# A change to a kernel

A Trainium2 kernel in raw Bass. Each change is traced through the code before it is run; then its result is given, and at the end why.

## The inputs

The reference program's inputs, by name, type and shape:

~~~text
L0_attn_x: float32 [2, 2048, 256]
L0_attn_w_qkv: float32 [256, 16, 192]
L0_attn_b_qkv: float32 [16, 192]
L0_attn_w_out: float32 [16, 64, 256]
L0_attn_b_out: float32 [256]
L0_ffn_w1_w: float32 [1024, 256]
L0_ffn_w1_s: float32 [1024]
L0_ffn_w2_w: float32 [1024, 256]
L0_ffn_w2_s: float32 [1024]
L0_ffn_h1_w: float32 [1024, 1024]
L0_ffn_h1_s: float32 [1024]
L0_ffn_h2_w: float32 [1024, 1024]
L0_ffn_h2_s: float32 [1024]
L0_ffn_w3_w: float32 [256, 1024]
L0_ffn_w3_s: float32 [256]
~~~

## The kernel

This version passes the check below. Parts that the changes do not touch are left out, as marked.

~~~python
from contextlib import ExitStack
import concourse.bass as bass
from concourse import mybir
# ... lines 4 to 9 stand in the diff
B, S, DM, H, DH = 2, 2048, 256, 16, 64
KD = DM // P
NT = S // P
PAIRS = H // 2
PAIR_COLS = 2 * 3 * DH
QK_COLS = 2 * 2 * DH
HALF = DH // 2
Q_SCALE = -1.0 / float(3 * DH) ** 0.5
BANK = 512
NEG_MASK = 1.0e12
ORDER = [t for g in range(NT // 4) for t in (NT - 2 - 2 * g, NT - 1 - 2 * g, 2 * g, 2 * g + 1)]
AHEAD = 3
TILES = 2 * NT
GROUPS = TILES // 2
HEAD_OF = [j // NT for j in range(TILES)]
TILE_OF = [ORDER[j % NT] for j in range(TILES)]
D_HID = 1024
MT = D_HID // P
TOK = 1024
CHUNKS = B * S // TOK
TT = TOK // P
EPS = 1e-5
PIECE = 512
PIECES = 3
def hold(eng, passed):
    eng.sem_inc(passed, 1)
def s_chunks(j):
    width = P * (TILE_OF[j] + 1)
    return [(c, min(BANK, width - c)) for c in range(0, width, BANK)]
# ... lines 39 to 43 left out
def attention(nc, ins, attn_dram, lo_max):
    ctx = ExitStack()
    with ctx:
        def sb(name, shape, dt=F32):
            return ctx.enter_context(nc.sbuf_tensor(name, shape, dt))
        def sem(name):
            return ctx.enter_context(nc.semaphore(name))
# ... lines 51 to 76 left out
        ident = sb("ident", [P, P])
# ... lines 78 to 86 left out
        at = 3 * PAIR_COLS
# ... lines 88 to 98 left out
        ps_t = ctx.enter_context(nc.psum_tensor("ps_t", [P, 3, BANK], F32))
# ... lines 100 to 103 left out
        x_loaded = sem("x_loaded")
# ... lines 105 to 136 left out
        sp_passed, pool_passed, dve_passed, pe_passed = (sem(f"{e}_passed") for e in ("sp", "pool", "dve", "pe"))
# ... lines 138 to 143 left out
        def _(sp):
            for dst, src in ((ident, "ident"), (fold, "fold"), (cos, "cos"), (sin, "sin"),
                             (rel, "rel"), (mask, "mask"), (slopes, "slopes")):
                sp.dma_start(dst[:], ins[src]).then_inc(consts_loaded, 16)
            def load_piece(b, p, r):
                sp.dma_start(piece, ins["slabs"][3 * p + 2 + r, :, bass.ds(b * PIECE, PIECE)]) \
                    .then_inc(piece_loaded, 16)
            def load_w(pair):
                sp.dma_start(w_raw[:], ins["w_qkv"][pair]).then_inc(w_loaded, 16)
                sp.dma_start(b_raw[0:1, :], ins["b_qkv"][pair]).then_inc(w_loaded, 16)
                sp.dma_start(b_raw[32:33, :], ins["b_qkv"][pair]).then_inc(w_loaded, 16)
            sp.wait_ge(ones_ready, 1)
            load_w(0)
            with sp.Fori(0, B) as b:
                sp.dma_start(long_rows[:, :, :], ins["x_t"][b]).then_inc(x_loaded, 16)
                with sp.Fori(0, PAIRS) as p:
                    it = b * PAIRS + p
                    sp.wait_ge(w_split, it + 1)
                    load_piece(b, p, 0)
                    for q in range(GROUPS):
                        if q in (1, 3):
                            sp.wait_ge(piece_split, (it * PIECES + q // 2 + 1) * 2)
                            load_piece(b, p, q // 2 + 1)
                        if q == 5:
                            sp.wait_ge(piece_split, (it + 1) * PIECES * 2)
                            load_w(p + 1)
# ... lines 170 to 176 stand in the diff
                    hold(sp, sp_passed)
            for par in range(2):
                sp.wait_ge(stored[par], 16 * (B * PAIRS * GROUPS // 2 + 1))
            sp.wait_ge(w_loaded, 48 * (B * PAIRS + 1))
            sp.wait_ge(piece_loaded, 16 * B * PAIRS * PIECES)
        @block.gpsimd
        def _(pool):
            pool.memset(b_raw[:], 0.0)
            pool.memset(b_st[:].bitcast(F32), 0.0)
            pool.memset(ones[:].bitcast(F32), 0.0)
            pool.drain()
            pool.memset(ones[0:1, :].bitcast(F32), 1.0)
            pool.drain()
            pool.memset(ones[32:33, :].bitcast(F32), 1.0).then_inc(ones_ready, 1)
            def split_w(lots):
                pool.wait_ge(w_loaded, lots * 48)
                hold(pool, pool_passed)
# ... lines 194 to 197 left out
                pool.tensor_tensor(w_lo[:], w_raw[:], w_hi[:].bitcast(F32), ALU.subtract).then_inc(w_hi_ready, 1)
                pool.wait_ge(w_hi_ready, lots * 2)
                pool.tensor_tensor(b_st[32:33, :], b_raw[32:33, :], b_hi[32:33, :].bitcast(F32),
                                   ALU.subtract).then_inc(w_split, 1)
                pool.wait_ge(w_split, lots)
                hold(pool, pool_passed)
            def split_piece(it, r):
                n = it * PIECES + r
# ... lines 206 to 208 left out
                hold(pool, pool_passed)
                pool.tensor_copy(piece_hi, piece).then_inc(piece_split, 1)
                pool.wait_ge(piece_split, n * 2 + 1)
                pool.tensor_tensor(piece_lo, piece, piece_hi.bitcast(F32), ALU.subtract).then_inc(piece_split, 1)
# ... lines 213 to 215 left out
            with pool.Fori(0, B * PAIRS) as it:
                for t in range(NT):
# ... lines 218 to 224 left out
                    for r in range(2):
                        sin_t = sin[:, t, r * HALF:(r + 1) * HALF].rearrange("p (a d) -> p a d", a=1)
                        out = by_sin[:, t % 2, :].rearrange("p (h r d) -> p h r d", h=4, r=2)[:, :, r, :]
                        last = pool.tensor_tensor(out, src[:, :, 1 - r, :],
                                                  sin_t.to_broadcast([P, 4, HALF]), ALU.mult)
                    last.then_inc(rope_mul, 1)
                pool.wait_ge(proj_done, (it + 1) * NT)
                hold(pool, pool_passed)
                for q in range(GROUPS):
# ... lines 234 to 237 left out
                    hi, lo = pt_of(q)
                    pool.memset(hi[:, last_key, 0:P].bitcast(F32), 0.0)
                    pool.memset(lo[:, last_key, 0:P].bitcast(F32), 0.0).then_inc(pt_zeroed, 1)
                    if q in (1, 2, 4):
                        split_piece(it, q // 2)
                    if q == 7:
                        pool.wait_ge(piece_done, (it + 1) * PIECES)
                        split_w(it + 2)
        @block.scalar
        def _(act):
            act.wait_ge(consts_loaded, 16 * n_consts)
            def build_bias(it, head, lo, hi):
                act.activation(bias_t[:, lo:hi], rel[:, lo:hi], ACT.Copy,
                               scale=slopes[:, bass.ds(it * 2 + head, 1)]).then_inc(bias_built, 1)
            act.preload_act_table(ACT.Exp)
            with act.Fori(0, B * PAIRS, PAIRS) as b0:
                act.wait_ge(x_loaded, b0 * 2 + 16)
                act.activation(x_hi[:], long_rows[:, :, :], ACT.Copy).then_inc(x_hi_ready, PAIRS)
                with act.Fori(b0, b0 + PAIRS) as it:
                    for step in range(NT + 2):
                        t = step
                        if t < NT:
                            act.wait_ge(proj_done, it * NT + t + 1)
                            if t == 0:
                                act.wait_ge(x_lo_ready, b0 + PAIRS)
# ... lines 263 to 268 left out
                            act.activation(v_st[:, :, t, 0:DH],
                                           proj[:, t % 3, QK_COLS:PAIR_COLS].rearrange("p (h d) -> p h d", h=2),
                                           ACT.Copy).then_inc(v_hi_ready, 1)
# ... lines 272 to 319 left out
        def _(dve):
# ... lines 321 to 323 left out
            with dve.Fori(0, B * PAIRS, PAIRS) as b0:
# ... lines 325 to 327 left out
                with dve.Fori(b0, b0 + PAIRS) as it:
# ... lines 329 to 404 left out
                    for j in range(TILES + 3):
# ... lines 406 to 413 left out
                        if j in (4, 8, 12):
# ... lines 415 to 417 left out
                            dve.tensor_reduce(lo_max[:, bass.ds(n, 1)], piece_lo.bitcast(F32),
                                              mybir.AxisListType.X, ALU.max,
                                              apply_absolute_value=True).then_inc(piece_done, 1)
        @block.tensor
        def _(pe):
            pe.wait_ge(consts_loaded, 16 * n_consts)
            pe.wait_ge(ones_ready, 1)
            with pe.Fori(0, B * PAIRS, PAIRS) as b0:
                pe.wait_ge(x_hi_ready, b0 + PAIRS)
                pe.wait_ge(x_lo_ready, b0 + PAIRS)
                hold(pe, pe_passed)
                with pe.Fori(b0, b0 + PAIRS) as it:
                    pe.wait_ge(w_split, it + 1)
                    for step in range(NT + 2):
                        t = step
                        if t < NT:
# ... lines 434 to 443 left out
                            last.then_inc(proj_done, 1)
                        t = step - 2
                        if t >= 0:
# ... lines 447 to 452 left out
                            last.then_inc(qk_turned, 1)
                    def score(j, chunks):
                        head, rows = HEAD_OF[j], slice(TILE_OF[j] * P, (TILE_OF[j] + 1) * P)
# ... lines 456 to 466 left out
                    def turn(j, c):
                        k0, n = t_chunks(j)[c]
# ... lines 469 to 473 left out
                        for k in range(n):
                            last = pe.transpose(ps_t[:, i % 3, k * P:(k + 1) * P],
                                                rows_of(j)[:, (k0 + k) * P:(k0 + k + 1) * P], ident[:])
                        last.then_inc(pt_turned, 1)
                    def weigh(q, half, quarter):
                        keys = TILE_OF[2 * q] + 2
                        head = HEAD_OF[2 * q]
                        hi, lo = pt_of(q)
# ... lines 482 to 486 left out
                        first = half * keys // 2
                        for k in range(first + quarter * keys // 8, first + (quarter + 1) * keys // 8):
                            for part in (hi, lo):
                                last = pe.matmul(ps_v[:, q % 2, :], v_st[:, head, k, :], part[:, k, :],
                                                 start=k == 0 and part is hi, stop=k == keys - 1 and part is lo)
                                if k == keys - 1 and part is lo:
                                    last.then_inc(pv_done, 1)
                    def add_parts(q):
                        pe.wait_ge(o_copied, it * GROUPS + q + 1)
                        for r in range(2):
                            last = pe.matmul(ps_n[:, q % 2, r * DH:(r + 1) * DH], o_sb[:, q % 2, r * P:(r + 1) * P],
                                             fold[:], start=True, stop=True)
                        last.then_inc(folded, 1)
# ... lines 500 to 509 left out
                            if r == 1 and j >= 4 and j % 2 == 0:
                                add_parts((j - 4) // 2)
                            if j + AHEAD < TILES:
                                score(j + AHEAD, range(r, r + 1))
                        if 2 <= j < TILES + 2:
                            for r in range(4):
                                weigh((j - 2) // 2, j % 2, r)
                    pe.wait_ge(biased, (it + 1) * S_ALL)
                    pe.wait_ge(pt_lo_ready, (it + 1) * T_ALL)
                    pe.wait_ge(normed, (it + 1) * GROUPS)
# ... lines 520 to 525 stand in the diff
    ctx = ExitStack()
    with ctx:
        def sb(name, shape, dt=F32):
# ... lines 529 to 538 stand in the diff
        ha_hi = sb("ha_hi", [P, MT, TOK], F32R)
        ha_lo = sb("ha_lo", [P, MT, TOK], F32R)
        hb_hi = sb("hb_hi", [P, MT, TOK], F32R)
        hb_lo = sb("hb_lo", [P, MT, TOK], F32R)
        silu = sb("silu", [P, 2, BANK])
        hid = sb("hid", [P, 2, BANK])
        ident = sb("ident_f", [P, P])
        s_hid = sb("s_hid", [P, 4, MT])
        b_out = sb("b_out", [P, DM])
        s_down = sb("s_down", [P, DM])
        eps = sb("eps", [P, 1])
        stats = sb("stats", [P, TT, 6])
        moments = sb("moments", [P, TT, 2])
        std = sb("std", [P, TT])
        rstd = sb("rstd", [P, TT])
# ... lines 554 to 571 stand in the diff
        acc_done = sem("acc_done")
        step_done = sem("step_done")
        var_ready = sem("var_ready")
        std_ready = sem("std_ready")
        y_ready = sem("y_ready")
        y_turned = sem("y_turned")
        y_hi_ready = sem("y_hi_ready")
        y_lo_ready = sem("y_lo_ready")
        up_done = sem("up_done")
        silu_ready = sem("silu_ready")
        gated = sem("gated")
        up_hi_ready = sem("up_hi_ready")
        up_lo_ready = sem("up_lo_ready")
        hid_done = sem("hid_done")
        gelu_ready = sem("gelu_ready")
# ... lines 587 to 605 stand in the diff
            sp.dma_start(ident[:], ins["ident"]).then_inc(consts_loaded, 16)
# ... lines 607 to 855 stand in the diff
            pe.wait_ge(flag_step, 4)
            with_lo = pe.value_load(rows_with_lo[0:1, 0:1])
            with pe.If(with_lo > 0):
                with pe.Fori(0, CHUNKS) as c:
                    chunk(c, True)
            with pe.If(with_lo < 1):
# ... lines 862 to 868 stand in the diff
def _constants():
    import numpy as np
    pos = np.arange(S, dtype=np.float32)
    inv_freq = (1.0 / np.float32(10000.0) ** (np.arange(0, DH, 2, dtype=np.float32) / np.float32(DH))).astype(np.float32)
    freqs = np.outer(pos, inv_freq).astype(np.float32)
    rows = lambda a: np.ascontiguousarray(a.reshape(NT, P, -1).transpose(1, 0, 2)).astype(np.float32)
    start = 2.0 ** (-8.0 / H)
    slope = np.array([start ** (h + 1) for h in range(H)], np.float32) * np.float32(8.0)
    slopes = np.zeros(48, np.float32)
    slopes[0:2 * H] = np.tile(slope, 2)
    dist = np.arange(P)[:, None] - (np.arange(S)[None, :] - (S - P))
    return {
        "ident": np.eye(P, dtype=np.float32),
        "fold": np.concatenate([np.eye(DH, dtype=np.float32)] * 2),
        "cos": rows(np.cos(freqs)),
        "sin": rows(np.concatenate([-np.sin(freqs), np.sin(freqs)], axis=1)),
# ... lines 885 to 888 left out
def kernel(L0_attn_x, L0_attn_w_qkv, L0_attn_b_qkv, L0_attn_w_out, L0_attn_b_out, L0_ffn_w1_w, L0_ffn_w1_s,
# ... lines 890 to 895 left out
    def by_pair(w):
        w = w.reshape(w.shape[0], PAIRS, 2, 3, DH).transpose(1, 0, 3, 2, 4).reshape(PAIRS, w.shape[0], PAIR_COLS)
        return np.concatenate([w, w[0:1]])
    w_qkv = by_pair(a(L0_attn_w_qkv)).reshape(PAIRS + 1, KD, P, PAIR_COLS).transpose(0, 2, 1, 3)
    rows_k = lambda w: w.reshape(2, 4, P, DM).transpose(0, 2, 1, 3).reshape(2, P, SLAB)
# ... lines 901 to 903 left out
    slabs = np.concatenate([
# ... lines 905 to 908 left out
    slabs = np.concatenate([slabs, slabs[-2:]])
# ... lines 910 to 921 left out
    feed, ins = {}, {}
    for name, v in arrays.items():
        feed[f"in_{name}"] = c(v)
        ins[name] = nc.dram_tensor(f"in_{name}", v.shape, mybir.dt.from_np(v.dtype), kind="ExternalInput").ap()
    out = nc.dram_tensor("out_rows", (B, S, DM), F32, kind="ExternalOutput").ap()
    program(nc, ins, out)
    return run_bass_kernel_spmd(nc, [feed], core_ids=[0]).results[0]["out_rows"]
~~~

## The check

Each version is built for the chip and then run in the instruction-level simulator with its race detector on. The run must end, and the outputs must be finite and agree with the reference within bounds. A version can fail by a data race, a semaphore race, a deadlock, NaN or inf, wrong values, a read of memory that it has not written, or a refusal by the build. The simulator fills memory that was never written with NaN and refuses most reads of bytes that still belong to an earlier tile. The race detector takes semaphore waits and drains, with what follows from them, as order. Queue order serves between TensorE's matmuls and transposes, except in the row-tile case below; on another engine it does not order a compute instruction's write after an earlier compute instruction's read, whatever the distance. It also counts as data races, when nothing orders them, two engines on one PSUM bank and 32-partition quadrant, reads included; two matmuls from different row tiles of one tiling mode into one bank and quadrant; and two Pool instructions in which different Q7 cores both read or both write the same 16 partitions, the cores being counted from each operand's start partition. A wait on an engine's compute instruction covers its earlier compute instructions. Most reads of SBUF or PSUM bytes last written under another tensor's name are refused, padding included.

## Change 1, to the kernel above

~~~diff
--- before.py
+++ after.py
@@ -4,6 +4,7 @@
 F32 = mybir.dt.float32
 F32R = mybir.dt.float32r
 F16 = mybir.dt.float16
+I32 = mybir.dt.int32
 ALU = mybir.AluOpType
 ACT = mybir.ActivationFunctionType
 P = 128
@@ -170,7 +171,7 @@
                         sp.wait_ge(normed, it * GROUPS + q + 1)
                         hold(sp, sp_passed)
                         first = TILE_OF[2 * q]
-                        dst = attn_dram[b, first:first + 2, :, 2 * p + HEAD_OF[2 * q], :]
+                        dst = attn_dram[bass.ds(b * NT + first, 2), :, 2 * p + HEAD_OF[2 * q], :]
                         sp.dma_start(dst.rearrange("t p d -> p t d"), o_nat[:, q % 2, :, :]) \
                             .then_inc(stored[q % 2], 16)
                     sp.wait_ge(pt_turned, (it + 1) * T_ALL)
@@ -520,6 +521,7 @@
                     hold(pe, pe_passed)
 SLABS = 2 + MT // 2 + 2 * MT + 2
 SLAB = 1024
+RING = 3
 SLAB_UP, SLAB_HID, SLAB_DOWN = 2, 2 + MT // 2, 2 + MT // 2 + 2 * MT
 HALVES = TOK // BANK
 def feed_forward(nc, ins, attn_dram, lo_max, out):
@@ -529,10 +531,9 @@
             return ctx.enter_context(nc.sbuf_tensor(name, shape, dt))
         def sem(name):
             return ctx.enter_context(nc.semaphore(name))
-        slab_raw = sb("slab_raw", [P, 2, SLAB])
-        slab_hi = sb("slab_hi", [P, 2, SLAB], F32R)
-        slab_lo = sb("slab_lo", [P, 2, SLAB], F32R)
-        attn = sb("attn", [P, 2, H * DH])
+        slab_raw = sb("slab_raw", [P, RING, SLAB])
+        slab_hi = sb("slab_hi", [P, RING, SLAB], F32R)
+        slab_lo = sb("slab_lo", [P, RING, SLAB], F32R)
         y_nat = sb("y_nat", [P, TT, DM])
         y_hi = sb("y_hi", [P, KD, TOK], F32R)
         y_lo = sb("y_lo", [P, KD, TOK], F32R)
@@ -554,18 +555,21 @@
         largest_lo = sb("largest_lo", [P, 1])
         has_lo = sb("has_lo", [P, 1])
         ones = sb("ones_f", [P, 1])
-        rows_with_lo = sb("rows_with_lo", [1, 1], mybir.dt.int32)
+        rows_with_lo = sb("rows_with_lo", [1, 1], I32)
+        attn = hb_lo[:].bitcast(F32)
+        at_hi, at_lo = hb_hi, ha_lo
         ps_m = ctx.enter_context(nc.psum_tensor("ps_m", [P, 4, BANK], F32))
         ps_acc = ctx.enter_context(nc.psum_tensor("ps_acc", [P, TT, DM], F32))
         consts_loaded = sem("f_consts_loaded")
         eps_ready = sem("eps_ready")
-        raw_loaded = [sem("raw_loaded_even"), sem("raw_loaded_odd")]
+        flag_step = sem("flag_step")
+        raw_loaded = [sem(f"raw_loaded_{i}") for i in range(RING)]
         slab_hi_ready = sem("slab_hi_ready")
         slab_ready = sem("slab_ready")
         slab_used = sem("slab_used")
-        x_loaded = sem("f_x_loaded")
-        attn_loaded = [sem("attn_loaded_even"), sem("attn_loaded_odd")]
+        x_loaded = [sem("f_x_loaded_a"), sem("f_x_loaded_b")]
         x_biased = sem("x_biased")
+        attn_loaded = [sem(f"attn_loaded_{i}") for i in range(TT // 2)]
         attn_turned = sem("attn_turned")
         attn_hi_ready = sem("attn_hi_ready")
         attn_lo_ready = sem("attn_lo_ready")
@@ -587,19 +591,27 @@
         hid_hi_ready = sem("hid_hi_ready")
         hid_lo_ready = sem("hid_lo_ready")
         out_ready = sem("out_ready")
-        out_stored = sem("out_stored")
-        flag_step = sem("flag_step")
-        sp_passed, pool_passed, dve_passed, pe_passed = (sem(f"f_{e}_passed") for e in ("sp", "pool", "dve", "pe"))
-        tokens = "(c t p) d -> c p t d"
-        x_rows = ins["x"].rearrange("b s d -> (b s) d").rearrange(tokens, t=TT, p=P)
-        out_rows = out.rearrange("b s d -> (b s) d").rearrange(tokens, t=TT, p=P)
-        attn_rows = attn_dram.rearrange("b t p h d -> (b t) p (h d)").rearrange("(c t) p d -> c t p d", t=TT)
+        out_stored = [sem("out_stored_a"), sem("out_stored_b")]
+        sp_passed, pool_passed, dve_passed = (sem(f"f_{e}_passed") for e in ("sp", "pool", "dve"))
+        HT = TT // 2
+        tokens = "(c g t p) d -> c g p t d"
+        x_rows = ins["x"].rearrange("b s d -> (b s) d").rearrange(tokens, g=2, t=HT, p=P)
+        out_rows = out.rearrange("b s d -> (b s) d").rearrange(tokens, g=2, t=HT, p=P)
+        attn_rows = attn_dram.rearrange("(c i t) p h d -> c i p t (h d)", i=TT // 2, t=2)
         UP_UNITS = MT * HALVES
         HID_UNITS = 2 * MT * HALVES
-        CHAIN = 3 * TT + 2 * (TT + 1)
+        CHAIN = (4 + 6) * (TT // 2) + 4
         n_consts = 4
+        def up_place(n):
+            return n // 4 * 2 + n % 2, n % 4 // 2
+        def up_units(m, half):
+            return m // 2 * 4 + half * 2 + m % 2 + 1
         def hid_place(n):
-            return n // UP_UNITS, n % UP_UNITS // HALVES, slice(n % HALVES * BANK, (n % HALVES + 1) * BANK)
+            return n // UP_UNITS, n % UP_UNITS // HALVES, n % HALVES
+        def half_cols(half):
+            return slice(half * BANK, (half + 1) * BANK)
+        def tile_cols(t):
+            return slice(t * P, (t + 1) * P)
         block = ctx.enter_context(nc.Block())
         @block.sync
         def _(sp):
@@ -607,249 +619,330 @@
             sp.dma_start(s_hid[:], ins["s_hid"]).then_inc(consts_loaded, 16)
             sp.dma_start(b_out[:], ins["b_out"].to_broadcast([P, DM])).then_inc(consts_loaded, 16)
             sp.dma_start(s_down[:], ins["s_down"].to_broadcast([P, DM])).then_inc(consts_loaded, 16)
-            for s in range(2):
+            for s in range(RING):
                 sp.dma_start(slab_raw[:, s, :], ins["slabs"][s]).then_inc(raw_loaded[s], 16)
             with sp.Fori(0, CHUNKS) as c:
-                sp.dma_start(y_nat[:], x_rows[c]).then_inc(x_loaded, 16)
+                for g in range(2):
+                    sp.dma_start(y_nat[:, g * HT:(g + 1) * HT, :], x_rows[c, g]).then_inc(x_loaded[g], 16)
                 for s in range(SLABS):
                     sp.wait_ge(slab_ready, c * SLABS + s + 1)
-                    sp.dma_start(slab_raw[:, s % 2, :], ins["slabs"][(s + 2) % SLABS]) \
-                        .then_inc(raw_loaded[s % 2], 16)
-                sp.wait_ge(out_ready, c * TT + TT)
-                sp.dma_start(out_rows[c], y_nat[:]).then_inc(out_stored, 16)
-                sp.wait_ge(out_stored, c * 16 + 16)
+                    sp.dma_start(slab_raw[:, s % RING, :], ins["slabs"][(s + RING) % SLABS]) \
+                        .then_inc(raw_loaded[s % RING], 16)
+                for g in range(2):
+                    sp.wait_ge(out_ready, c * TT + (g + 1) * HT)
+                    sp.dma_start(out_rows[c, g], y_nat[:, g * HT:(g + 1) * HT, :]).then_inc(out_stored[g], 16)
+                for g in range(2):
+                    sp.wait_ge(out_stored[g], c * 16 + 16)
                 hold(sp, sp_passed)
-            sp.wait_ge(out_stored, CHUNKS * 16)
-            for par in range(2):
-                sp.wait_ge(raw_loaded[par], 16 * (CHUNKS * SLABS // 2 + 1))
+            for g in range(2):
+                sp.wait_ge(out_stored[g], CHUNKS * 16)
+            for i in range(RING):
+                sp.wait_ge(raw_loaded[i], 16 * (CHUNKS * SLABS // RING + 1))
         @block.gpsimd
         def _(pool):
             pool.memset(eps[:], EPS).then_inc(eps_ready, 1)
             def split(s, loads, lots):
-                pool.wait_ge(raw_loaded[s % 2], loads * 16)
+                i = s % RING
+                pool.wait_ge(raw_loaded[i], loads * 16)
                 hold(pool, pool_passed)
-                pool.tensor_copy(slab_hi[:, s % 2, :], slab_raw[:, s % 2, :]).then_inc(slab_hi_ready, 1)
+                pool.tensor_copy(slab_hi[:, i, :], slab_raw[:, i, :]).then_inc(slab_hi_ready, 1)
                 pool.wait_ge(slab_hi_ready, lots)
-                pool.tensor_tensor(slab_lo[:, s % 2, :], slab_raw[:, s % 2, :],
-                                   slab_hi[:, s % 2, :].bitcast(F32), ALU.subtract).then_inc(slab_ready, 1)
-            split(0, 1, 1)
-            split(1, 1, 2)
+                pool.tensor_tensor(slab_lo[:, i, :], slab_raw[:, i, :],
+                                   slab_hi[:, i, :].bitcast(F32), ALU.subtract).then_inc(slab_ready, 1)
+            for s in range(RING):
+                split(s, 1, s + 1)
             pool.wait_ge(consts_loaded, 16 * n_consts)
             with pool.Fori(0, CHUNKS) as c:
-                pool.wait_ge(x_loaded, c * 16 + 16)
                 for t in range(TT):
-                    last = pool.tensor_tensor(y_nat[:, t, :], y_nat[:, t, :], b_out[:], ALU.add)
-                    last.then_inc(x_biased, 1)
+                    if t % HT == 0:
+                        pool.wait_ge(x_loaded[t // HT], c * 16 + 16)
+                    pool.tensor_tensor(y_nat[:, t, :], y_nat[:, t, :], b_out[:], ALU.add).then_inc(x_biased, 1)
                 for s in range(SLABS):
                     pool.wait_ge(slab_used, c * SLABS + s + 1)
-                    split(s, c * (SLABS // 2) + s // 2 + 2, c * SLABS + s + 3)
+                    split(s, c * (SLABS // RING) + s // RING + 2, c * SLABS + s + RING + 1)
         @block.scalar
         def _(act):
-            def load_attn(c, t):
-                act.dma_start(attn[:, t % 2, :], attn_rows[c, t]).then_inc(attn_loaded[t % 2], 16)
+            def load_attn(c):
+                for i in range(TT // 2):
+                    act.dma_start(attn[:, 2 * i:2 * i + 2, :], attn_rows[c, i]).then_inc(attn_loaded[i], 16)
+            act.preload_act_table(ACT.Sqrt)
+            load_attn(0)
             act.wait_ge(eps_ready, 1)
             act.wait_ge(consts_loaded, 16 * n_consts)
             with act.Fori(0, CHUNKS) as c:
-                load_attn(c, 0)
-                load_attn(c, 1)
+                def sqrt(n, g):
+                    act.wait_ge(var_ready, (c * 2 + n) * TT + (g + 1) * HT)
+                    act.activation(std[:, g * HT:(g + 1) * HT], moments[:, g * HT:(g + 1) * HT, 1], ACT.Sqrt,
+                                   bias=eps[:]).then_inc(std_ready, 1)
+                def y_high(u):
+                    act.wait_ge(y_turned, c * (TT // 2) + u + 1)
+                    act.activation(y_hi[:, :, u * 2 * P:(u + 1) * 2 * P].rearrange("p k (t c) -> p t k c", t=2),
+                                   ps_acc[:, 2 * u:2 * u + 2, :].rearrange("p t (k c) -> p t k c", k=KD),
+                                   ACT.Copy).then_inc(y_hi_ready, 1)
                 for u in range(2 * TT):
                     t, k0 = u // 2, u % 2 * 4
                     act.wait_ge(attn_turned, c * 2 * TT + u + 1)
-                    act.activation(hb_hi[:, k0:k0 + 4, t * P:(t + 1) * P],
+                    act.activation(at_hi[:, k0:k0 + 4, tile_cols(t)],
                                    ps_m[:, u % 4, :].rearrange("p (k c) -> p k c", k=4), ACT.Copy) \
                         .then_inc(attn_hi_ready, 1)
-                    if u % 2 and t + 2 < TT:
-                        load_attn(c, t + 2)
-                def sqrt(n):
-                    act.wait_ge(var_ready, (c * 2 + n) * TT)
-                    act.activation(std[:], moments[:, :, 1], ACT.Sqrt, bias=eps[:]).then_inc(std_ready, 1)
-                sqrt(1)
-                for u in range(TT // 2):
-                    act.wait_ge(y_turned, c * (TT // 2) + u + 1)
-                    act.activation(y_hi[:, :, u * 2 * P:(u + 1) * 2 * P].rearrange("p k (t c) -> p t k c", t=2),
-                                   ps_m[:, u % 4, :].rearrange("p (t k c) -> p t k c", t=2, k=KD), ACT.Copy) \
-                        .then_inc(y_hi_ready, 1)
+                sqrt(0, 0)
+                y_high(0)
+                y_high(1)
+                sqrt(0, 1)
+                act.preload_act_table(ACT.Silu)
                 for n in range(UP_UNITS + 1):
+                    if n == 2:
+                        y_high(2)
+                        y_high(3)
                     if n < UP_UNITS:
+                        m, half = up_place(n)
                         act.wait_ge(up_done, c * UP_UNITS + n + 1)
                         if n >= 2:
                             act.wait_ge(gated, c * UP_UNITS + n - 1)
                         act.activation(silu[:, n % 2, :], ps_m[:, n % 2 * 2, :], ACT.Silu,
-                                       scale=s_hid[:, 0, n // HALVES:n // HALVES + 1]).then_inc(silu_ready, 1)
+                                       scale=s_hid[:, 0, m:m + 1]).then_inc(silu_ready, 1)
+                    else:
+                        act.preload_act_table(ACT.Gelu)
                     if n >= 1:
-                        m, cols = (n - 1) // HALVES, slice((n - 1) % HALVES * BANK, ((n - 1) % HALVES + 1) * BANK)
+                        m, half = up_place(n - 1)
                         act.wait_ge(gated, c * UP_UNITS + n)
-                        act.activation(ha_hi[:, m, cols], hid[:, (n - 1) % 2, :], ACT.Copy).then_inc(up_hi_ready, 1)
+                        act.activation(ha_hi[:, m, half_cols(half)], hid[:, (n - 1) % 2, :], ACT.Copy) \
+                            .then_inc(up_hi_ready, 1)
                 for n in range(HID_UNITS):
-                    layer, m, cols = hid_place(n)
+                    layer, m, half = hid_place(n)
                     act.wait_ge(hid_done, c * HID_UNITS + n + 1)
                     if n >= 2:
                         act.wait_ge(hid_lo_ready, c * HID_UNITS + n - 1)
                     act.activation(hid[:, n % 2, :], ps_m[:, n % 4, :], ACT.Gelu,
                                    scale=s_hid[:, 2 + layer, m:m + 1]).then_inc(gelu_ready, 1)
                     act.wait_ge(gelu_ready, c * HID_UNITS + n + 1)
-                    act.activation((ha_hi if layer else hb_hi)[:, m, cols], hid[:, n % 2, :], ACT.Copy) \
+                    act.activation((ha_hi if layer else hb_hi)[:, m, half_cols(half)], hid[:, n % 2, :], ACT.Copy) \
                         .then_inc(hid_hi_ready, 1)
-                sqrt(2)
+                with act.If(c < CHUNKS - 1):
+                    load_attn(c + 1)
+                act.preload_act_table(ACT.Sqrt)
+                sqrt(1, 0)
+                sqrt(1, 1)
         @block.vector
         def _(dve):
             dve.memset(ones[:], 1.0)
-            dve.tensor_reduce(largest_lo[:], lo_max[:, 0:B * PAIRS * PIECES], mybir.AxisListType.X,
-                              ALU.max,
-                                              apply_absolute_value=True).then_inc(flag_step, 1)
+            dve.tensor_reduce(largest_lo[:], lo_max[:, 0:B * PAIRS * PIECES], mybir.AxisListType.X, ALU.max,
+                              apply_absolute_value=True).then_inc(flag_step, 1)
             dve.wait_ge(flag_step, 1)
             dve.tensor_scalar(has_lo[:], largest_lo[:], 0.0, None, ALU.is_gt).then_inc(flag_step, 1)
             dve.wait_ge(flag_step, 3)
             dve.tensor_copy(rows_with_lo[:], ps_m[0:1, 0, 0:1]).then_inc(flag_step, 1)
             dve.wait_ge(consts_loaded, 16 * n_consts)
             with dve.Fori(0, CHUNKS) as c:
-                for u in range(2 * TT):
-                    t, k0 = u // 2, u % 2 * 4
-                    dve.wait_ge(attn_hi_ready, c * 2 * TT + u + 1)
-                    dve.tensor_tensor(hb_lo[:, k0:k0 + 4, t * P:(t + 1) * P],
-                                      ps_m[:, u % 4, :].rearrange("p (k c) -> p k c", k=4),
-                                      hb_hi[:, k0:k0 + 4, t * P:(t + 1) * P].bitcast(F32), ALU.subtract) \
-                        .then_inc(attn_lo_ready, 1)
                 steps = [0]
+                stats_step = {}
                 def chained(op):
                     steps[0] += 1
                     op.then_inc(step_done, 1)
-                def wait_chain(back=0):
-                    dve.wait_ge(step_done, c * CHAIN + steps[0] - back)
-                def layernorm(n, ready):
-                    for t in range(TT):
-                        chained(dve.bn_stats(stats[:, t, :], y_nat[:, t, :]))
-                    for t in range(TT):
-                        wait_chain(TT - 1 - t)
+                    return steps[0]
+                def wait_step(n):
+                    dve.wait_ge(step_done, c * CHAIN + n)
+                def attn_low(t):
+                    for u in (2 * t, 2 * t + 1):
+                        k0 = u % 2 * 4
+                        dve.wait_ge(attn_hi_ready, c * 2 * TT + u + 1)
+                        dve.tensor_tensor(at_lo[:, k0:k0 + 4, tile_cols(t)],
+                                          ps_m[:, u % 4, :].rearrange("p (k c) -> p k c", k=4),
+                                          at_hi[:, k0:k0 + 4, tile_cols(t)].bitcast(F32), ALU.subtract) \
+                            .then_inc(attn_lo_ready, 1)
+                def pair_stats(added, tiles):
+                    for t in tiles:
+                        wait_step(added[t])
+                        stats_step[t] = chained(dve.bn_stats(stats[:, t, :], y_nat[:, t, :]))
+                def add_x(pair):
+                    tiles = (2 * pair, 2 * pair + 1)
+                    dve.wait_ge(acc_done, c * 2 * TT + tiles[1] + 1)
+                    added = {}
+                    for t in tiles:
+                        dve.wait_ge(x_biased, c * TT + t + 1)
+                        added[t] = chained(dve.tensor_tensor(y_nat[:, t, :], ps_acc[:, t, :], y_nat[:, t, :], ALU.add))
+                    pair_stats(added, tiles)
+                def add_y(pair):
+                    tiles = (2 * pair, 2 * pair + 1)
+                    dve.wait_ge(acc_done, c * 2 * TT + TT + tiles[1] + 1)
+                    scaled, added = {}, {}
+                    for t in tiles:
+                        scaled[t] = chained(dve.tensor_tensor(silu[:, t % 2, 0:DM], ps_acc[:, t, :], s_down[:],
+                                                              ALU.mult))
+                    for t in tiles:
+                        wait_step(scaled[t])
+                        added[t] = chained(dve.tensor_tensor(y_nat[:, t, :], silu[:, t % 2, 0:DM], y_nat[:, t, :],
+                                                             ALU.add))
+                    pair_stats(added, tiles)
+                def moments_of(g):
+                    for t in range(g * HT, (g + 1) * HT):
+                        wait_step(stats_step[t])
                         hold(dve, dve_passed)
                         dve.bn_aggr(moments[:, t, :], stats[:, t, :]).then_inc(var_ready, 1)
-                    dve.wait_ge(std_ready, c * 2 + n)
-                    chained(dve.reciprocal(rstd[:], std[:]))
-                    wait_chain()
-                    for t in range(TT):
+                def normalize(n, g, ready):
+                    half = slice(g * HT, (g + 1) * HT)
+                    dve.wait_ge(std_ready, c * 4 + n * 2 + g + 1)
+                    wait_step(chained(dve.reciprocal(rstd[:, half], std[:, half])))
+                    for t in range(g * HT, (g + 1) * HT):
                         dve.tensor_scalar(y_nat[:, t, :], y_nat[:, t, :], moments[:, t, 0:1], rstd[:, t:t + 1],
                                           ALU.subtract, ALU.mult).then_inc(ready, 1)
-                for t in range(TT):
-                    dve.wait_ge(x_biased, c * TT + t + 1)
-                    dve.wait_ge(acc_done, c * 2 * TT + (t | 1) + 1)
-                    chained(dve.tensor_tensor(y_nat[:, t, :], ps_acc[:, t, :], y_nat[:, t, :], ALU.add))
-                wait_chain()
-                layernorm(1, y_ready)
-                for u in range(TT // 2):
+                def y_low(u):
                     dve.wait_ge(y_hi_ready, c * (TT // 2) + u + 1)
                     view = lambda a: a[:, :, u * 2 * P:(u + 1) * 2 * P].rearrange("p k (t c) -> p t k c", t=2)
-                    dve.tensor_tensor(view(y_lo), ps_m[:, u % 4, :].rearrange("p (t k c) -> p t k c", t=2, k=KD),
+                    dve.tensor_tensor(view(y_lo), ps_acc[:, 2 * u:2 * u + 2, :].rearrange("p t (k c) -> p t k c", k=KD),
                                       view(y_hi).bitcast(F32), ALU.subtract).then_inc(y_lo_ready, 1)
+                attn_low(0)
+                attn_low(1)
+                for t in range(2, TT):
+                    attn_low(t)
+                    if t == 4:
+                        add_x(0)
+                    if t == 6:
+                        add_x(1)
+                        moments_of(0)
+                normalize(0, 0, y_ready)
+                add_x(2)
+                y_low(0)
+                y_low(1)
+                add_x(3)
+                moments_of(1)
+                normalize(0, 1, y_ready)
                 for n in range(UP_UNITS + 1):
+                    if n == 2:
+                        y_low(2)
+                        y_low(3)
                     if n < UP_UNITS:
-                        m = n // HALVES
+                        m, half = up_place(n)
                         if n >= 2:
                             dve.wait_ge(up_lo_ready, c * UP_UNITS + n - 1)
                         dve.wait_ge(silu_ready, c * UP_UNITS + n + 1)
                         dve.scalar_tensor_tensor(hid[:, n % 2, :], ps_m[:, n % 2 * 2 + 1, :], s_hid[:, 1, m:m + 1],
                                                  silu[:, n % 2, :], ALU.mult, ALU.mult).then_inc(gated, 1)
                     if n >= 1:
-                        m, cols = (n - 1) // HALVES, slice((n - 1) % HALVES * BANK, ((n - 1) % HALVES + 1) * BANK)
+                        m, half = up_place(n - 1)
                         dve.wait_ge(up_hi_ready, c * UP_UNITS + n)
-                        dve.tensor_tensor(ha_lo[:, m, cols], hid[:, (n - 1) % 2, :], ha_hi[:, m, cols].bitcast(F32),
-                                          ALU.subtract).then_inc(up_lo_ready, 1)
+                        dve.tensor_tensor(ha_lo[:, m, half_cols(half)], hid[:, (n - 1) % 2, :],
+                                          ha_hi[:, m, half_cols(half)].bitcast(F32), ALU.subtract) \
+                            .then_inc(up_lo_ready, 1)
                 for n in range(HID_UNITS):
-                    layer, m, cols = hid_place(n)
+                    layer, m, half = hid_place(n)
                     dve.wait_ge(hid_hi_ready, c * HID_UNITS + n + 1)
-                    dve.tensor_tensor((ha_lo if layer else hb_lo)[:, m, cols], hid[:, n % 2, :],
-                                      (ha_hi if layer else hb_hi)[:, m, cols].bitcast(F32),
+                    dve.tensor_tensor((ha_lo if layer else hb_lo)[:, m, half_cols(half)], hid[:, n % 2, :],
+                                      (ha_hi if layer else hb_hi)[:, m, half_cols(half)].bitcast(F32),
                                       ALU.subtract).then_inc(hid_lo_ready, 1)
-                for t in range(TT):
-                    dve.wait_ge(acc_done, c * 2 * TT + TT + (t | 1) + 1)
-                    chained(dve.tensor_tensor(silu[:, t % 2, 0:DM], ps_acc[:, t, :], s_down[:], ALU.mult))
-                    wait_chain()
-                    chained(dve.tensor_tensor(y_nat[:, t, :], silu[:, t % 2, 0:DM], y_nat[:, t, :], ALU.add))
-                wait_chain()
-                layernorm(2, out_ready)
+                for g in range(2):
+                    add_y(2 * g)
+                    add_y(2 * g + 1)
+                    moments_of(g)
+                    normalize(1, g, out_ready)
                 assert steps[0] == CHAIN, steps[0]
         @block.tensor
         def _(pe):
             def chunk(c, lo_weights):
-                for u in range(2 * TT):
-                    t, k0 = u // 2, u % 2 * 4
-                    if u % 2 == 0:
-                        pe.wait_ge(attn_loaded[t % 2], (c * (TT // 2) + t // 2 + 1) * 16)
-                    if u >= 4:
-                        pe.wait_ge(attn_lo_ready, c * 2 * TT + u - 3)
-                    for k in range(4):
-                        last = pe.transpose(ps_m[:, u % 4, k * P:(k + 1) * P],
-                                            attn[:, t % 2, (k0 + k) * P:(k0 + k + 1) * P], ident[:])
-                    last.then_inc(attn_turned, 1)
-                def rows_out(first, hi, lo):
-                    for half in range(2):
-                        s = first + half
-                        pe.wait_ge(slab_ready, c * SLABS + s + 1)
-                        for t in range(TT):
-                            for kk in range(4):
-                                k = half * 4 + kk
-                                wh = slab_hi[:, s % 2, kk * DM:(kk + 1) * DM]
-                                wl = slab_lo[:, s % 2, kk * DM:(kk + 1) * DM]
-                                rows = slice(t * P, (t + 1) * P)
-                                pe.matmul(ps_acc[:, t, :], hi[:, k, rows], wh, start=k == 0 and t % 2 == 0,
-                                          stop=False, skip_group_check=True)
-                                if first < SLAB_UP or lo_weights:
-                                    pe.matmul(ps_acc[:, t, :], hi[:, k, rows], wl, start=False, stop=False,
-                                              skip_group_check=True)
-                                last = pe.matmul(ps_acc[:, t, :], lo[:, k, rows], wh, start=False,
-                                                 stop=k == MT - 1, skip_group_check=True)
-                            if half:
-                                last.then_inc(acc_done, 1)
-                        pe.drain().then_inc(slab_used, 1)
-                pe.wait_ge(attn_lo_ready, (c + 1) * 2 * TT)
-                rows_out(0, hb_hi, hb_lo)
-                for u in range(TT // 2):
+                def turn_attn(t):
+                    if t % 2 == 0:
+                        pe.wait_ge(attn_loaded[t // 2], c * 16 + 16)
+                    for u in (2 * t, 2 * t + 1):
+                        if u >= 4:
+                            pe.wait_ge(attn_lo_ready, c * 2 * TT + u - 3)
+                        for k in range(4):
+                            last = pe.transpose(ps_m[:, u % 4, k * P:(k + 1) * P],
+                                                attn[:, t, (u % 2 * 4 + k) * P:(u % 2 * 4 + k + 1) * P], ident[:])
+                        last.then_inc(attn_turned, 1)
+                def rows_out(t, s, half, hi, lo, with_lo):
+                    for kk in range(4):
+                        k = half * 4 + kk
+                        wh = slab_hi[:, s % RING, kk * DM:(kk + 1) * DM]
+                        wl = slab_lo[:, s % RING, kk * DM:(kk + 1) * DM]
+                        pe.matmul(ps_acc[:, t, :], hi[:, k, tile_cols(t)], wh, start=k == 0 and t % 2 == 0,
+                                  stop=False, skip_group_check=True)
+                        if with_lo:
+                            pe.matmul(ps_acc[:, t, :], hi[:, k, tile_cols(t)], wl, start=False, stop=False,
+                                      skip_group_check=True)
+                        last = pe.matmul(ps_acc[:, t, :], lo[:, k, tile_cols(t)], wh, start=False,
+                                         stop=k == MT - 1, skip_group_check=True)
+                    if half:
+                        last.then_inc(acc_done, 1)
+                def turn_y(u):
                     pe.wait_ge(y_ready, c * TT + 2 * u + 2)
-                    for t in range(2):
+                    for t in (2 * u, 2 * u + 1):
                         for k in range(KD):
-                            last = pe.transpose(ps_m[:, u % 4, (t * KD + k) * P:(t * KD + k + 1) * P],
-                                                y_nat[:, 2 * u + t, k * P:(k + 1) * P], ident[:])
+                            last = pe.transpose(ps_acc[:, t, k * P:(k + 1) * P], y_nat[:, t, k * P:(k + 1) * P],
+                                                ident[:])
                     last.then_inc(y_turned, 1)
-                pe.wait_ge(y_lo_ready, (c + 1) * (TT // 2))
-                def product(out, s, at, hi, lo, cols, tiles):
+                def product(out, s, at, hi, lo, half, tiles, inputs_ready=None):
                     for k in range(tiles):
-                        wh = slab_hi[:, s % 2, at + k * P:at + (k + 1) * P]
-                        wl = slab_lo[:, s % 2, at + k * P:at + (k + 1) * P]
-                        pe.matmul(out, wh, hi[:, k, cols], start=k == 0, stop=False)
-                        last = pe.matmul(out, wh, lo[:, k, cols], start=False,
+                        if inputs_ready:
+                            inputs_ready(k)
+                        wh = slab_hi[:, s % RING, at + k * P:at + (k + 1) * P]
+                        wl = slab_lo[:, s % RING, at + k * P:at + (k + 1) * P]
+                        pe.matmul(out, wh, hi[:, k, half_cols(half)], start=k == 0, stop=False)
+                        last = pe.matmul(out, wh, lo[:, k, half_cols(half)], start=False,
                                          stop=k == tiles - 1 and not lo_weights)
                         if lo_weights:
-                            last = pe.matmul(out, wl, hi[:, k, cols], start=False, stop=k == tiles - 1)
+                            last = pe.matmul(out, wl, hi[:, k, half_cols(half)], start=False, stop=k == tiles - 1)
                     return last
+                turn_attn(0)
+                turn_attn(1)
+                pe.wait_ge(slab_ready, c * SLABS + 2)
+                for t in range(TT):
+                    if t + 2 < TT:
+                        turn_attn(t + 2)
+                    pe.wait_ge(attn_lo_ready, c * 2 * TT + 2 * t + 2)
+                    for half in range(2):
+                        rows_out(t, half, half, at_hi, at_lo, True)
+                    if t == TT - 2:
+                        turn_y(0)
+                        turn_y(1)
+                pe.drain().then_inc(slab_used, 2)
                 for n in range(UP_UNITS):
-                    m, cols = n // HALVES, slice(n % HALVES * BANK, (n % HALVES + 1) * BANK)
+                    m, half = up_place(n)
                     s = SLAB_UP + m // 2
-                    if n % (2 * HALVES) == 0:
+                    if n % 4 == 0:
                         pe.wait_ge(slab_ready, c * SLABS + s + 1)
+                    if n == 0:
+                        pe.wait_ge(y_lo_ready, c * (TT // 2) + 2)
+                    if n == 2:
+                        turn_y(2)
+                        turn_y(3)
+                        pe.wait_ge(y_lo_ready, c * (TT // 2) + 4)
                     if n >= 2:
                         pe.wait_ge(gated, c * UP_UNITS + n - 1)
                     for w in range(2):
-                        last = product(ps_m[:, n % 2 * 2 + w, :], s, (m % 2 * 2 + w) * KD * P, y_hi, y_lo, cols, KD)
+                        last = product(ps_m[:, n % 2 * 2 + w, :], s, (m % 2 * 2 + w) * KD * P, y_hi, y_lo, half, KD)
                     last.then_inc(up_done, 1)
-                    if n % (2 * HALVES) == 2 * HALVES - 1:
+                    if n % 4 == 3:
                         pe.drain().then_inc(slab_used, 1)
-                pe.wait_ge(up_lo_ready, (c + 1) * UP_UNITS)
                 for n in range(HID_UNITS):
-                    layer, m, cols = hid_place(n)
+                    layer, m, half = hid_place(n)
                     s = SLAB_HID + layer * MT + m
                     if n % HALVES == 0:
                         pe.wait_ge(slab_ready, c * SLABS + s + 1)
-                    if n == UP_UNITS:
-                        pe.wait_ge(hid_lo_ready, c * HID_UNITS + UP_UNITS)
-                    elif n >= 4:
+                    if n < 2:
+                        pe.wait_ge(gated, c * UP_UNITS + UP_UNITS - 1 + n)
+                    elif n < 4:
+                        pe.wait_ge(gated, (c + 1) * UP_UNITS)
+                    else:
                         pe.wait_ge(gelu_ready, c * HID_UNITS + n - 3)
+                    def inputs_ready(k):
+                        if layer:
+                            pe.wait_ge(hid_lo_ready, c * HID_UNITS + HALVES * k + half + 1)
+                        else:
+                            pe.wait_ge(up_lo_ready, c * UP_UNITS + up_units(k, half))
                     hi, lo = (hb_hi, hb_lo) if layer else (ha_hi, ha_lo)
-                    product(ps_m[:, n % 4, :], s, 0, hi, lo, cols, MT).then_inc(hid_done, 1)
+                    product(ps_m[:, n % 4, :], s, 0, hi, lo, half, MT, inputs_ready if m == 0 else None) \
+                        .then_inc(hid_done, 1)
                     if n % HALVES == HALVES - 1:
                         pe.drain().then_inc(slab_used, 1)
-                pe.wait_ge(hid_lo_ready, (c + 1) * HID_UNITS)
-                rows_out(SLAB_DOWN, ha_hi, ha_lo)
-                pe.wait_ge(out_ready, (c + 1) * TT)
-                hold(pe, pe_passed)
+                for g in range(2):
+                    for half in range(2):
+                        if g == 0:
+                            pe.wait_ge(slab_ready, c * SLABS + SLAB_DOWN + half + 1)
+                        pe.wait_ge(hid_lo_ready, c * HID_UNITS + UP_UNITS + HALVES * (half * 4 + 3) + g + 1)
+                        for t in range(g * HT, (g + 1) * HT):
+                            rows_out(t, SLAB_DOWN + half, half, ha_hi, ha_lo, lo_weights)
+                        if g == 1:
+                            pe.drain().then_inc(slab_used, 1)
             pe.wait_ge(flag_step, 2)
             pe.matmul(ps_m[0:1, 0, 0:1], has_lo[:], ones[:], start=True, stop=True).then_inc(flag_step, 1)
             pe.wait_ge(consts_loaded, 16 * n_consts)
@@ -862,7 +955,7 @@
                 with pe.Fori(0, CHUNKS) as c:
                     chunk(c, False)
 def program(nc, ins, out):
-    attn_dram = nc.dram_tensor("attn_scratch", (B, NT, P, H, DH), F32, kind="Internal").ap()
+    attn_dram = nc.dram_tensor("attn_scratch", (B * NT + TT, P, H, DH), F32, kind="Internal").ap()
     with nc.sbuf_tensor("lo_max", [P, (B * PAIRS + PAIRS) * PIECES], F32) as lo_max:
         attention(nc, ins, attn_dram, lo_max)
         feed_forward(nc, ins, attn_dram, lo_max, out)
~~~

### Trace

1. The hunks, in diff order:
   - Alias `I32`.
   - Attention store `dst`: indexes a flat `attn_dram` of 40 tiles.
   - `RING = 3`.
   - `slab_*` grow to three slots; tensor `attn` is dropped.
   - `attn` becomes an F32 view of `hb_lo`; `at_hi, at_lo = hb_hi, ha_lo`.
   - Semaphores: three `raw_loaded`, four `attn_loaded`, `x_loaded` and `out_stored` split in two; `pe_passed` is gone.
   - `CHAIN`, `up_place`, `up_units`, `hid_place` are new or altered.
   - SP: half-chunk x loads and stores, three-slot slab refills.
   - Pool: three-slot splits.
   - ACT: attn prefetch, half sqrt, y from `ps_acc`, table preloads.
   - DVE: add and layernorm steps interleaved by pair.
   - PE: interleaved transposes and `rows_out`, y transposes into `ps_acc`, per-k input waits; the chunk-wide waits on `up_lo_ready`, `hid_lo_ready` and `out_ready` are removed.
   - DRAM scratch gets `TT` extra tiles.

2. Scratch indices. `b * NT + first` reaches at most 16+14, so the slice ends at 32 of 40. `attn_rows` has 40/(4·2) = 5 chunks, so the symbolic `c + 1` stays in bounds. `act.If(c < CHUNKS - 1)` keeps chunk 4 from being read. Each transfer matches as [128, 2, 1024] on both sides.

3. Space. The main bytes per partition are slabs 36864, y_nat 8192, y_hi/lo 16384, ha/hb 131072, silu and hid 8192, constants about 2.7 KB, and statistics plus `lo_max` under 1 KB. The total is near 204100, against about 208 KiB. It fits.

4. Slab ring. `SLABS` = 2+4+16+2 = 24, divisible by 3. Pool's first three splits give `slab_ready` 3. At c=0, s=0, Pool waits `slab_used` 1, then `raw_loaded[0]` 32, then `slab_hi_ready` 4, which is its own fourth copy. At c=3, s=23 the load count is 24+7+2 = 33, equal to SP's final 16·33. The first PE phase uses slots 0 and 1 and gives `slab_used` 2. The last uses slabs 22 and 23 in slots 1 and 2, releasing each only in g=1. No slot is overwritten early.

5. Does the attn prefetch into `hb_lo` hit layer-1 matmuls? ACT waits `hid_done` c·32+32 at n=31 before `load_attn(c + 1)`. That completion covers every earlier PE read. DVE's layer-0 writes end at n=15, and ACT has waited for `hid_lo_ready` c·32+31. PE waits `attn_loaded[t // 2]` before reading. The line `act.wait_ge(hid_done, c * HID_UNITS + n + 1)` closes it.

6. `ps_m` in the attention phase. `turn_attn` at u=4 waits `attn_lo_ready` 1, so bank 0 is free of both readers. At u=15 it waits 12. The next chunk's u=0..3 follow PE's wait for `hid_lo_ready` c·32+32 (half=1, g=1), so all Gelu reads are over.

7. `ps_acc`. `add_x(0)` reads bank 0 after `acc_done` c·16+2, when PE has left tiles 0 and 1. `turn_y(0)` rewrites bank 0 after `y_ready`, a later DVE instruction. At t=6 the PE waits for `y_ready` 4. All attn tiles have been turned by t=5, so ACT reaches `sqrt(0, 0)` and DVE reaches `normalize(0, 0, y_ready)`: no cycle. The next chunk's t=0 waits `attn_lo_ready`, incremented after all `add_y` reads on DVE. Each even tile's first matmul clears the bank bits and the odd tile then overwrites its own clear columns, as the Trainium skill's PSUM page states for `first_mm`.

8. Layernorm counts. Pairs give (4+6)·4 = 40 steps and the reciprocals 4, which is 44 = `CHAIN`. `var_ready` targets are c·16 + n·8 + 4 or 8; `std_ready` targets are c·4+1 to c·4+4. `silu` reuse between `add_y` pairs is closed by `wait_step(added[t])`.

9. Up phase. `up_place` gives 0:(0,0), 1:(1,0), 2:(0,1), 3:(1,1). Units 0 and 1 need y tiles 0–3, under `y_lo_ready` 2. At n=2, `turn_y(2)` and `turn_y(3)` precede the wait for 4, and ACT and DVE place their y work at the same n. The last unit, 15, is (7,1).

10. Hidden-phase PSUM. n=0 writes bank 0, last used by up unit 14; the wait is `gated` c·16+15, which closes it. n=1..3 wait 16. n≥4 waits for the Gelu of n−4. These close for `ps_m`.

11. Hidden-phase inputs. For n=0 (layer 0, m 0, half 0), `inputs_ready(k)` waits `up_lo_ready` at `up_units(k, 0)`. For k=7 that is 3·4+0+1+1 = 14. For n=1, k=7 gives 16. The operands read by n=0 are therefore ready. The removed line was `pe.wait_ge(up_lo_ready, (c + 1) * UP_UNITS)`. What else did it protect? It also ordered the reads of `hid` ahead of the first Gelu.

12. The `hid` slots at the phase change, on DVE:
   - Loop n=14: `gated` becomes 15, then the low part of unit 13 gives `up_lo_ready` 14.
   - Loop n=15: waits 14, gates unit 15 (`gated` 16), waits `up_hi_ready` 15, then reads `hid[:, (n - 1) % 2, :]`, slot 0, for unit 14; `up_lo_ready` 15.
   - Loop n=16: reads slot 1 for unit 15; `up_lo_ready` 16.

13. On ACT, loop n=16 waits `gated` 16 and copies unit 15 to `ha_hi`. Then hidden n=0 waits `hid_done` c·32+1, skips `if n >= 2`, and runs `act.activation(hid[:, n % 2, :], ps_m[:, n % 4, :], ACT.Gelu, ...)`, writing slot 0. Is DVE's slot-0 read for unit 14 ordered before this? ACT has only `gated` 16, which DVE increments before that read. `hid_done` 1 comes from PE n=0, whose waits are `gated` 15, `up_lo_ready` at most 14, and a slab split that depends on Pool, SP and PE. None carries `up_lo_ready` 15. No path exists.

14. ACT's own slot-0 read, the unit-14 copy giving `up_hi_ready` 15, stands in the same position: DVE waits 15 only after `gated` 16, so no wait returns that completion to ACT before the Gelu. The preload of the Gelu table is on ACT and cannot order DVE's read. Slot 1 is different: n=1 follows `hid_done` 2, and PE n=1 waited `up_lo_ready` 16, so it closes.

15. Remaining reuse. `ha_hi` layer-1 writes follow `hid_done` 17, past all layer-0 matmuls. In the down phase, g=0 waits 23 then 31 and g=1 waits 24 then 32, matching units 16+2k+g. x loads of the next chunk follow `out_stored` in both halves. No deadlock appears in these places.

16. The forecast rests on steps 12 to 14. In the first chunk, DVE's subtraction for up unit 14 reads `hid` slot 0 while the Gelu of hidden unit 0 writes it, with nothing ordering them. The matmuls of PE n=0 probably leave enough time for right values, but elapsed time is not order to the detector. Ring counts, banks and bounds hold, so this race should be the first failure.

Verdict before the run: it fails with a data race (chance of passing: 4 in 100).

### Result

The version failed with a data race.

~~~text
RaceCondition: Single-core race (core 0)
WRITE(hid) without proper synchronization with prior op READ(hid) which is DVE instruction #5549, but this WRITE is only synchronized with DVE instructions through #5548.
Prior Instruction I-5136 : DVE TensorTensor wait:S[up_hi_ready]>=R[DVE_tmp_5124] out=[dt.float32r@ha_lo_set+6656:[[8192, 128], [1, 512]]] in=[dt.float32@hid_set:[[1024, 128], [1, 512]], dt.float32@ha_hi_set+6656:[[8192, 128], [1, 512]]] op=AluOpType.subtract  update:S[up_lo_ready]++1
Current Instruction I-4537 : ACT Activation wait:S[hid_done]>=R[Activation_tmp_4534] out=[dt.float32@hid_set:[[1024, 128], [1, 512]]] in=[dt.float32@ps_m_set:[[2048, 128], [1, 512]], 0, dt.float32@s_hid_set+16:[[32, 128], [1, 1]], 0] func=ActivationFunctionType.Gelu  update:S[gelu_ready]++1
~~~

## Trying a fix

Steps 12 to 14 found it: the prior READ(hid) is DVE's subtract with `up_lo_ready` (`ha_lo` +6656, unit 14), and the WRITE(hid) is ACT's Gelu at n=0. ACT needs a count of `up_lo_ready` of at least 15 in the chunk; waiting there keeps the PE's early start.

~~~diff
--- before.py
+++ after.py
@@ -711,4 +711,6 @@
                 for n in range(HID_UNITS):
                     layer, m, half = hid_place(n)
+                    if n == 0:
+                        act.wait_ge(up_lo_ready, (c + 1) * UP_UNITS)
                     act.wait_ge(hid_done, c * HID_UNITS + n + 1)
                     if n >= 2:
~~~

The sixteenth `up_lo_ready` of the chunk follows DVE's reads of both `hid` slots, and through `up_hi_ready` 16 ACT's own copies. ACT has issued those copies before the new wait, so no cycle arises. The next chunk's increments need later ACT copies, so no semaphore race is expected. PE's per-k waits stay. The main risk is a second fault hidden in the prefetch, the `ps_acc` reuse or the conditional load. Chance of passing: 86 in 100.

The patched version passed the check.

The run confirms that the race is gone and that no other fault shows in the check, though nothing was run on a chip. The patch cures the fault. Its one wait, at n=0, asks for 16 where slot 0 needs 15, so the first Gelu gives up its overlap with DVE's last up-phase subtraction. An `else` beside `if n >= 2`, asking for 15 and then 16, would avoid that.

## Why change 1 failed

The deciding rule is that a write needs an ordering path from the completion of the earlier read. It is the check's own rule. The overview page of the Trainium skill calls engines independent and unsynchronised access a real hazard, so a chip lacks this order too. Before the change, PE's `pe.wait_ge(up_lo_ready, (c + 1) * UP_UNITS)` made the first `hid_done` imply that DVE had finished reading `hid`.

The trace in hindsight. Steps 12 to 14 decided it, and the message names the pair that steps 12 and 13 describe.

Step 5 is false in "ACT has waited for `hid_lo_ready` c·32+31": at n=31 the code waits for `c * HID_UNITS + n - 1`, that is c·32+30. Its conclusion holds, because layer 0 needs only 16.

Step 14's second pair, ACT's unit-14 copy reading slot 0 before the Gelu, is not named by the message. The patched version orders it too, since DVE waits for `up_hi_ready` 15 before the subtraction that gives `up_lo_ready` 15.

To carry over. When a bulk wait before a phase is split into per-operand waits, list every buffer the old wait protected, including scratch slots that the next phase overwrites, and check that each last read still reaches the new writer.
